# A change to a kernel

A Trainium2 kernel in raw Bass. Each change is traced through the code before it is run; then its result is given, and at the end why.

## The inputs

From the reference program:

~~~python
kernel_name = 'mk_gps_d1_gnn_r8_ea4e23'
~~~

The reference program's inputs, by name, type and shape:

~~~text
x: float32 [12500, 256]
src: int32 [212500]
dst: int32 [212500]
edge_weight: float32 [212500]
L0_gnn_weight: float32 [256, 256]
L0_mix_Wqkv: float32 [768, 256]
L0_mix_ln1_g: float32 [256]
L0_mix_ln1_b: float32 [256]
L0_mix_W1: float32 [256, 256]
L0_mix_b1: float32 [256]
L0_mix_W2: float32 [256, 256]
L0_mix_b2: float32 [256]
L0_mix_ln2_g: float32 [256]
L0_mix_ln2_b: float32 [256]
L0_ffn_attention_mask: float32 [8, 1, 1, 512]
L0_ffn_wr: float32 [256, 1]
L0_ffn_br: float32 [1]
L0_ffn_w1: float32 [256, 1024]
L0_ffn_b1: float32 [1024]
L0_ffn_w2: float32 [1024, 256]
L0_ffn_b2: float32 [256]
~~~

## The kernel

This version passes the check below. Parts that the changes do not touch are left out, as marked.

~~~python
import concourse.bass as bass
from concourse import mybir
from contextlib import ExitStack
import numpy as np
N, C, E, HEADS, HID, NQKV = 12500, 256, 212500, 8, 1024, 768
P = 128
CC = C // P
NT = (N + P - 1) // P
LASTROWS = N - (NT - 1) * P
KEEP = max(1, int(0.5 * N)) - 1
FP = -(-KEEP // (2 * P))
EPS_LN, EPS_ATTN = 1e-5, 1e-6
T = 13
SBE = T * P
NSB = -(-E // SBE)
# ... lines 16 to 18 left out
S = 2 * PC
NPR = PC * P
V = 6
QD = 4
# ... lines 23 to 40 left out
def gps_layer_kernel(nc, x, src, dst, edge_weight, gnn_w, wqkv, ln1_g, ln1_b, w1, b1, w2, b2,
# ... lines 42 to 58 left out
    with ExitStack() as ctx:
# ... lines 60 to 76 left out
        before = sb("before", [P, P], BF16)
        ones_b = sb("ones_b", [P, P], BF16)
        zeros_b = sb("zeros_b", [P, 208], BF16)
        onesf = sb("onesf", [P, P])
# ... lines 81 to 85 left out
        meta = sb("meta", [P, 4], I32)
# ... lines 87 to 99 left out
        firstb = sb("firstb", [P, NSB], I32)
# ... lines 101 to 103 left out
        rs = sb("rs", [P, G])
        nb = sb("nb", [P, G])
        rz = sb("rz", [P, 2 * HEADS])
        tk = sb("tk", [P, 8])
        tki = tk[:, :].bitcast(I32)
# ... lines 109 to 119 left out
        def part(at, *shape, of=acc):
# ... lines 121 to 144 left out
        rsrc, rdst, rew, fbkt, floc, fdrel = (part(k * SBE, SBE) for k in range(6))
# ... lines 146 to 150 left out
        wraw = part(at + 2 * SBE, 10, C)
        tabl = part(at, 16, NSB)
        w1b = part(at + 2 * SBE + 10 * C, CC, C)
        bcmp = part(at + 16 * NSB, GJ, NT)
        at += QD * SBE
        prod_h = [half(a, SBE, acc, F16) for a in (at, at + SBE // 2, 5 * SBE, 5 * SBE + SBE // 2)]
        wmixs = part(at, 2 * CC * C)
        at += SBE
        wT = part(at, SBE)
# ... lines 160 to 162 left out
        pairs = part(at, NSB)
# ... lines 164 to 171 left out
        x_g = [part(0, G, C, of=node), part(0, G, C, of=mb)]
        r1t = part(G * C, 2, C, of=node)
        zrow = part(G * C + 2 * C, 2 * RW, of=node)
# ... lines 175 to 181 left out
        gw_s = part(3456, CC, C, of=mb)
# ... lines 183 to 187 left out
        xnT_b = [part(k * C, C) for k in range(2)]
        eq, rq, ek, rk, kk = (part((2 + 2 * k) * C, 2, C) for k in range(5))
        vext = part(12 * C, 2, CC, P + 1)
        qTb = [part((15 + 2 * k) * C, 2, C) for k in range(2)]
# ... lines 192 to 196 left out
        qTm, xnb, xb, x1, x1T, hT = (part(2 * C * k, 2, C, of=node) for k in range(6))
        sums = part(0, KB, 2 * C, of=node)
        ohw = part(0, 2, BT * P, of=mb)
        gb_row = mb[0:1, 1024:1024 + GJ * P].bitcast(I32)
        vec2 = part(2048, 2, C, of=mb)
        FB2, WR = range(2)
        wts, idx, place, rstd = (part(2560 + k * NT, NT, of=mb) for k in range(4))
        mv = part(2560 + 4 * NT, NT, 2, of=mb)
        scr = part(2560 + 6 * NT, 4 * NT, of=mb)
        ohb = half(2560 + 10 * NT, 4 * NT, mb).rearrange("p (k n) -> p k n", k=4)
        newt_t = part(2560 + 12 * NT, 3, NT, of=mb)
        bits = part(2560 + 15 * NT, 16, 6, of=mb).bitcast(I32)
        x3 = [node[:, 0:GC], tabs[:, 2 * CC * HID:2 * CC * HID + GC]]
        prod = rowflat[:, 0:2 * GC].rearrange("p (s t c) -> p s t c", s=2, t=G)
        x3T, fo, base, fy = (part(4 * C * k, 2, 2 * C) for k in range(4))
        xc = [part(16 * C + s * 2 * RW, 2, RW) for s in range(2)]
        fhT = rowflat[:, 0:2 * 8 * 2 * P].rearrange("p (s m r) -> p s m r", s=2, m=HID // P)
        ps = ctx.enter_context(nc.psum_tensor("ps", [P, 8, 512], F32))
        HT, TRI, SLOT, TPX, SUPP = 0, 1, 2, 6, 7
        PRM, TP, MSG, KVA, QPS, KVPS = 0, 1, 2, 4, 5, 6
        POS = 256
# ... lines 218 to 221 left out
        (raw_ready, tab_mm, tab_read, viol_ready, viol_mm, flag_ready) = (sem(n) for n in (
            "raw_ready", "tab_mm", "tab_read", "viol_ready", "viol_mm", "flag_ready"))
# ... lines 224 to 229 left out
        (slotr_ready, slot_tr, slots_done, g_ready, cs_mm, d_ready, delta_mm, first_ready, first_mm) = (
            sem(n) for n in ("slotr_ready", "slot_tr", "slots_done", "g_ready", "cs_mm", "d_ready", "delta_mm",
                             "first_ready", "first_mm"))
# ... lines 233 to 254 left out
        (qT_in, xnb_in, x_in, t_mm, x1_ready, x1T_mm, x1T_ready, h_mm, h_ready, y_mm, mix_done) = (sem(n) for n in (
            "qT_in", "xnb_in", "x_in", "t_mm", "x1_ready", "x1T_mm", "x1T_ready", "h_mm", "h_ready", "y_mm",
            "mix_done"))
        fw_in, w_in, w2_in, t_read, xnb_read, xb_ready, y_left = (sem(n) for n in (
            "fw_in", "w_in", "w2_in", "t_read", "xnb_read", "xb_ready", "y_left"))
# ... lines 260 to 282 left out
        NA = NT // 2
        FRONT, BACK = 0, 2
# ... lines 285 to 290 left out
        def blocks_of_main(eng, step, chain=None, mixed=0, attention=True):
# ... lines 292 to 297 left out
            step(h0, 1, mix=0, front=True)
            step(h0 + 1, 0, mix=1, front=True, mid=True)
            step(h0 + 1, 1, mix=2, front=True, mid=True, back=True)
            turns = (NA - 4) // 2
            with eng.Fori(0, turns) as g:
                if chain is not None:
                    chain.enter(g, 2 * mixed)
                for k in range(2):
                    step(g + h0 + 2, k, mix=2 * g + 3 + k, front=True, mid=True, back=True)
# ... lines 307 to 309 left out
            while b < NSB:
                if m < NA + 2:
                    step(b // 2, b % 2, mix=m, front=m < NA, mid=m <= NA, back=True)
# ... lines 313 to 318 left out
        def _(sp):
# ... lines 320 to 367 left out
            def stage_out(s, g, i, more):
# ... lines 369 to 371 left out
                if more:
                    sp.wait_ge(xn_out[s], 16 * (i + 1))
                    sp.sem_inc(passed, 1)
                    more(s, g + 2)
# ... lines 376 to 379 left out
            def head_step(i, more, first=False):
                for s in range(2):
# ... lines 382 to 386 left out
                    stage_out(s, 2 * i + s, i, more)
# ... lines 388 to 402 left out
            sp.wait_ge(first_ready, 2)
            def window(i, k):
                first = sp.value_load(firstb[0:1, ds(i, 1)], min_val=0, max_val=N - 1)
# ... lines 406 to 419 left out
            def x_back(m, last=False):
                sp.dma_start(xb[:, 0, :], x[ds(2 * P * m, P), :]).then_inc(x_in, 16)
                if last:
                    sp.dma_start(xb[0:LASTROWS, 1, :], x[(NT - 1) * P:N, :]).then_inc(x_in, 16)
                else:
                    sp.dma_start(xb[:, 1, :], x[ds(2 * P * m + P, P), :]).then_inc(x_in, 16)
            def step(h, k, att=None, last_att=False, mix=None, front=False, mid=False, back=False):
# ... lines 427 to 431 left out
                more = mix is not None and front and not (isinstance(mix, int) and mix == NA - 1)
# ... lines 433 to 435 left out
                if more:
                    sp.wait_ge(t_mm, mix + 1)
                    qT_load(mix + 1)
# ... lines 439 to 459 left out
                if more:
                    sp.wait_ge(xnb_read, mix + 1)
                    xnb_load(mix + 1)
                if mid:
                    sp.wait_ge(mix_done, MIX0 + 2 * (mix - 1))
                    x_back(mix - 1, isinstance(mix, int) and mix == NA)
# ... lines 466 to 469 left out
            sp.wait_ge(flag_ready, 2)
            sp.sem_inc(cleared_first, FIRST0)
            early = sp.value_load(meta[0:1, 3:4], min_val=1, max_val=CLEARS)
# ... lines 473 to 491 left out
            steps = sp.value_load(meta[0:1, 1:2], min_val=1, max_val=NGMAX // RG + 1)
# ... lines 493 to 532 left out
        def _(pool):
# ... lines 534 to 545 left out
            g.memset(onesf[:, :], 1.0).then_inc(iotas, 1)
# ... lines 547 to 573 left out
            pool.wait_ge(flag_ready, 2)
            pool.wait_ge(first_ready, 2)
            pool.wait_ge(clear_ok, 1)
            wide = pool.value_load(meta[0:1, 2:3], min_val=0, max_val=NSB)
            def step(h, k, att=None, last_att=False, mix=None, front=False, mid=False, back=False):
                i = 2 * h + k
                first = isinstance(i, int) and i == 0
                pool.wait_ge(pos_ready, i + 1)
                pool.wait_ge(meta_out, i + 1)
                pool.wait_ge(ds_out, i + 1)
                if isinstance(i, int) and i == MIDSB:
                    pool.wait_ge(clear_ok, 2)
                pool.sem_inc(passed, 1)
                with pool.If(wide > 0):
                    g.tensor_tensor(dsg[:, :], dslot[:, k, :], firstb[:, ds(i, 1)].to_broadcast([P, S]),
                                    ALU.add).then_inc(dsg_ready, 1)
                    pool.wait_ge(dsg_ready, i + 1)
                    pool.wait_ge(row_ready, ROW0 + PC * (i + 1))
                    pool.sem_inc(passed, 1)
                    for s in range(S):
                        r = rowbuf[:, S * k + s, 0:C]
                        g.indirect_dma_start(g3[:, :], None, sup_d,
                                             bass.IndirectOffsetOnAxis(dsg[:, s:s + 1].bitcast(U32), 0)).then_inc(gath, 16)
                        pool.wait_ge(gath, 16 * (S * i + s + 1))
                        pool.sem_inc(passed, 1)
                        g.tensor_tensor(r, g3[:, 0:C], g3[:, C:2 * C], ALU.add).then_inc(gadd, 1)
                        pool.wait_ge(gadd, 2 * (S * i + s) + 1)
                        pool.sem_inc(passed, 1)
                        g.tensor_tensor(r, r, g3[:, 2 * C:3 * C], ALU.add).then_inc(gadd, 1)
                        pool.wait_ge(gadd, 2 * (S * i + s) + 2)
                        pool.sem_inc(passed, 1)
                for c in range(PC):
                    pool.wait_ge(row_ready, ROW0 + PC * i + c + 1)
                    pool.sem_inc(passed, 1)
                    g.indirect_dma_start(pairs_d, bass.IndirectOffsetOnAxis(posu[:, PC * k + c:PC * k + c + 1], 0),
                                         rowbuf[:, S * k + 2 * c:S * k + 2 * c + 2, :].rearrange("p a b -> p (a b)"),
                                         None).then_inc(scat[k], 16)
# ... lines 611 to 617 stand in the diff
                                        ALU.add).then_inc(xb_ready, 1)
            step(0, 0)
            step(0, 1)
            with pool.Fori(1, NA // 2) as h:
                for k in range(2):
                    step(h, k)
            blocks_of_main(pool, step, attention=False)
            pool.sem_inc(acc_done, ACC0)
            pool.wait_ge(gb_in, 16)
            g.iota(bits[:, :, :], [[2, 16], [0, 6]], base=0, channel_multiplier=0).then_inc(bits_ready, 1)
            pool.wait_ge(mix_done, MIX0 + 2 * NA)
            steps = pool.value_load(meta[0:1, 1:2], min_val=1, max_val=NGMAX // RG + 1)
            with pool.Fori(0, steps) as i:
                for k in range(KB):
                    for h in range(2):
                        group = RG * i + 2 * k + h
                        at = pool.value_load(gb_row[0:1, ds(group + 1, 1)], min_val=0, max_val=(NT - 1) * C)
                        pool.wait_ge(sums_ready, SUM0 + KB * i + k + 1)
                        pool.wait_ge(acc_done, ACC0 + group)
                        g.tensor_tensor(acc[:, ds(at, C)], acc[:, ds(at, C)], sums[:, k, h * C:(h + 1) * C],
                                        ALU.add).then_inc(acc_done, 1)
            def sort_rows(i, s, first=False):
                pool.wait_ge(sel_ready, (G + 3) * (2 * i + s + 1))
                pool.sem_inc(passed, 1)
                for t in range(G):
                    g.indirect_dma_start(rows_d, bass.IndirectOffsetOnAxis(posu[:, s * G + t:s * G + t + 1], 0),
                                         rowbuf[:, s * G + t, :], None).then_inc(sel_out[s], 16)
                if not first:
                    pool.wait_ge(sel_out[1 - s], 16 * G * (i + s))
                    pool.sem_inc(sel_left, 1)
            pool.sem_inc(sel_left, SEL0)
            pool.sem_inc(fo_free, FO0)
            sort_rows(0, 0, first=True)
            sort_rows(0, 1)
            with pool.Fori(1, NG // 2) as i:
# ... lines 653 to 670 left out
            with pool.Fori(0, FP // 2) as i:
                for s in range(2):
                    base_fetch(2 * i + s + 1, 1 - s)
                    rows_out(2 * i + s, s)
            rows_out(FP - 1, 0)
            pool.wait_ge(fo_out, 32 * FP)
        @block.tensor
        def _(pe):
            mm, tp = nc.tensor.matmul, nc.tensor.transpose
            pe.sem_inc(exp_mm, EXP0)
            pe.sem_inc(kv_acc, KVACC0)
            pe.sem_inc(grp_mm, GRP0)
            pe.sem_inc(slot_mm, SLOT0)
            pe.sem_inc(ht_mm, HT0)
            pe.wait_ge(consts, 7)
            pe.wait_ge(iotas, 8)
            def blocks(job, items):
                if job >= 8:
                    pe.wait_ge(tab_read, job - 7)
                for k, a in enumerate(items):
                    last = tp(ps[:, job % 8, k * P:(k + 1) * P], a, ident[:, :])
                last.then_inc(tab_mm, 1)
            pe.wait_ge(wraw_in, 112)
            for job, (rows, c) in enumerate((([0, 1, 2, 3], 0), ([4, 5], 0), ([0, 1, 2, 3], 1), ([4, 5], 1))):
                blocks(job, [wraw[:, r, c * P:(c + 1) * P] for r in rows])
            for job, at in ((4, 6), (5, 8)):
                blocks(job, [wraw[:, at + r, c * P:(c + 1) * P] for c in range(CC) for r in range(2)])
            for k, tab in enumerate((fbkt, floc, rew, fdrel)):
                if k == 2:
                    pe.wait_ge(ew_in, 48)
                else:
                    pe.wait_ge(raw_ready, (2, 4, 0, 6)[k])
                for q in range(4):
                    n = min(4, T - 4 * q)
# ... lines 705 to 715 stand in the diff
                        last = mm(ps[:, SLOT + b, 208 * u:208 * u + 208], zeros_b[:, 0:P], zeros_b[:, :],
                                  start=start and u == 0, stop=stop and u == 1)
                return last
            def kv_bounds(start, stop):
                for u in range(2):
                    last = mm(ps[:, KVA, u * (P + 1):(u + 1) * (P + 1)], zeros_b[:, 0:P], zeros_b[:, 0:P + 1],
                              start=start and u == 0, stop=stop and u == 1)
                return last
            slot_bounds(True, False)
            def heads(j, par):
                pe.wait_ge(ohT_ready, QD * (j + 1))
                pe.wait_ge(scan_done, j)
                for t in range(T):
                    last = mm(ps[:, HT, :], ident_h, ohT[:, QD * par:QD * (par + 1), t * P:(t + 1) * P],
                              start=t == 0, stop=t == T - 1)
                last.then_inc(ht_mm, 1)
            def bases(j):
                pe.wait_ge(pairs_ready, j + 1)
                pe.wait_ge(bias_ready, j)
                mm(ps[:, TRI, 0:QD], tri, small[:, 2, :], start=True, stop=True).then_inc(tri_mm, 1)
            def slots(j, k):
                pe.wait_ge(prod_made, 2 * QD + QD * j + k + 1)
                pe.sem_inc(passed, 1)
                for b in range(4):
                    last = mm(ps[:, SLOT + b, 0:416], onecol[:, ds(P - 1 - (QD * j + k), P)],
                              prod_h[k][:, 416 * b:416 * (b + 1)], start=False, stop=False)
                last.then_inc(slot_mm, 1)
            def xn_transpose(i, s, t):
                n = 2 * G * i + G * s + t
                pe.wait_ge(xn_ready, n + 1)
                pe.wait_ge(xnT_ready, XNT0 + n)
                for c in range(CC):
                    last = tp(ps[:, TPX, c * P:(c + 1) * P], x_g[s][:, t, c * P:(c + 1) * P], ident[:, :])
                last.then_inc(tr_mm, 1)
            def support(i, s, t):
                n = 2 * G * i + G * s + t
                if t + 1 < G:
                    xn_transpose(i, s, t + 1)
                pe.wait_ge(xnT_ready, XNT0 + n + 1)
                pe.wait_ge(sup_ready, SUP0 + n)
                for c in range(CC):
                    last = mm(ps[:, SUPP, 0:C], xnT_g[s][:, t, c * P:(c + 1) * P], gw_s[:, c, :],
                              start=c == 0, stop=c == CC - 1)
                last.then_inc(sup_mm, 1)
            def quad(j, par, more=True, tile=lambda k: None):
                if more:
# ... lines 762 to 772 stand in the diff
                    xn_transpose(i, s, 0)
                    quad(4 * i + 2 * s, 0, tile=lambda k: support(i, s, k))
                    quad(4 * i + 2 * s + 1, 1, tile=lambda k: support(i, s, QD + k) if QD + k < G else None)
            for j in range(2 * NG, NQ):
                quad(j, j % 2, more=j + 1 < NQ)
            slot_bounds(False, True).then_inc(slot_mm, 1)
            pe.wait_ge(g_ready, 2)
            mm(ps[:, HT, 0:NT], tabl[:, 0, :], tabl[:, 1, 0:NT], start=True, stop=True)
            mm(ps[:, HT, P:P + 1], tri, gcol[:, :], start=True, stop=True).then_inc(cs_mm, 1)
            pe.wait_ge(g_ready, 3)
            mm(ps[0:1, HT, P + 1:P + 2], tabl[:, 13, 0:1], onesf[:, 0:1], start=True, stop=True).then_inc(cs_mm, 1)
            pe.wait_ge(slotr_ready, 4)
            for q in range(4):
                for r in range(min(4, T - 4 * q)):
                    last = tp(ps[:, SLOT + q, r * P:(r + 1) * P], slotr[:, (4 * q + r) * P:(4 * q + r + 1) * P], ident[:, :])
                last.then_inc(slot_tr, 1)
            pe.wait_ge(d_ready, 1)
            mm(ps[:, TRI, 0:NSB], tabl[:, 2, :], tabl[:, 3, :], start=True, stop=True).then_inc(delta_mm, 1)
            pe.wait_ge(slots_done, 4)
            pe.wait_ge(del_ready, 1)
            pe.wait_ge(sup_ready, SUP0 + NT)
            kv_bounds(True, False)
            def perm(i):
                pe.wait_ge(rhs_ready, i + 1)
                for t in range(T):
                    last = mm(ps[:, PRM, 0:S * V], ohp[:, t, :], rhs[:, t, :, :].rearrange("p s v -> p (s v)"),
                              start=t == 0, stop=t == T - 1)
                last.then_inc(perm_mm, 1)
            def rows_transpose(i, k):
                pe.wait_ge(drel_ready, i + 1)
                tp(ps[0:S, TP, 0:P], wl[:, k, :, 2], ident[:, :]).then_inc(drelT_mm, 1)
            def positions(i):
                pe.wait_ge(g_made, i + 1)
                pe.sem_inc(passed, 1)
                q = ps[:, TP, POS:POS + 3 * PC]
                mm(q, ident_b[:, :], qtab[:, :, :].rearrange("p c v -> p (c v)"), start=True, stop=False)
                for c in range(PC):
                    last = mm(ps[:, TP, POS + 3 * c:POS + 3 * c + 3], gq[:, c * P:(c + 1) * P],
                              delt[:, ds(i, 1), :].rearrange("p a v -> p (a v)"), start=False, stop=c == PC - 1)
                last.then_inc(pos_mm, 1)
            def expand(h, k, c):
# ... lines 814 to 820 left out
                for u in range(2):
                    s = 2 * c + u
                    for v in range(3):
                        last = mm(ps[:, MSG + (k + c) % 2, u * C:(u + 1) * C], oht[:, s * P:(s + 1) * P],
                                  win[:, k, v * C:(v + 1) * C], start=v == 0, stop=v == 2)
                last.then_inc(exp_mm, 1)
            def qkv(h, k, n, u):
                pe.wait_ge(xnTb_in[u], 16 * (2 * h + k + 1))
                pe.wait_ge(elu_a, 5 * n + 7)
                for m in range(CC):
                    for c in range(CC):
                        last = mm(ps[:, QPS, u * C + m * P:u * C + (m + 1) * P], wqkvT[:, c, m * P:(m + 1) * P],
                                  xnT_b[u][:, c * P:(c + 1) * P], start=c == 0, stop=c == CC - 1)
                last.then_inc(q_mm, 1)
                for c in range(CC):
                    last = mm(ps[:, KVPS + u, :], xnT_b[u][:, c * P:(c + 1) * P], wqkvT[:, c, C:3 * C],
                              start=c == 0, stop=c == CC - 1)
                last.then_inc(kv_mm, 1)
            def kv_sum(n, u):
                pe.wait_ge(elu_v, ELUV0 + 3 * n + 3)
                pe.wait_ge(elu_a, ELUA0 + 5 * n + 5)
                for c in range(CC):
                    last = mm(ps[:, KVA, c * (P + 1):(c + 1) * (P + 1)], kk[:, u, c * P:(c + 1) * P],
                              vext[:, u, c, :], start=False, stop=False)
                last.then_inc(kv_acc, 1)
            def attend(m):
                pe.wait_ge(qT_in, 16 * (m + 1))
                pe.wait_ge(t_read, 2 * m + 2)
                for u in range(2):
                    for c in range(CC):
                        last = mm(ps[:, TPS + u, c * (P + 4):(c + 1) * (P + 4)], qTm[:, u, c * P:(c + 1) * P],
# ... lines 852 to 861 left out
            def mlp_up(m):
                pe.wait_ge(x1T_ready, m + 1)
                for o in range(CC):
                    for c in range(CC):
                        last = mm(ps[:, HPS, o * C:(o + 1) * C], w1T[:, c, o * P:(o + 1) * P], x1T[:, c, :],
                                  start=c == 0, stop=c == CC - 1)
                last.then_inc(h_mm, 1)
            def mlp_down(m):
                pe.wait_ge(h_ready, H0 + 2 * (m + 1))
                pe.wait_ge(y_left, m + 1)
                for u in range(2):
                    for o in range(CC):
                        mm(ps[:, YPS, u * C:(u + 1) * C], hT[:, o, u * P:(u + 1) * P], w2T[:, o, :],
                           start=o == 0, stop=False)
                    for c in range(CC):
                        mm(ps[:, YPS, u * C + c * P:u * C + (c + 1) * P], x1T[:, c, u * P:(u + 1) * P], diag_g1[:, c, :],
                           start=False, stop=False)
                    last = mm(ps[:, YPS, u * C:(u + 1) * C], onesf[0:1, :], vec[0:1, B2, :], start=False, stop=True)
                last.then_inc(y_mm, 1)
            def step(h, k, att=None, last_att=False, mix=None, front=False, mid=False, back=False):
# ... lines 882 to 887 left out
                if front:
                    if static and mix == 0:
# ... lines 890 to 892 left out
                    attend(mix)
                expand(h, k, 0)
                if mid:
                    x1_transpose(mix - 1)
# ... lines 897 to 903 left out
                if mid:
                    mlp_up(mix - 1)
# ... lines 906 to 914 left out
                if mid:
                    mlp_down(mix - 1)
# ... lines 917 to 935 left out
            pe.wait_ge(mix_done, MIX0 + 2 * NA)
            pe.wait_ge(row_ready, ROW0 + PC * NSB)
            steps = pe.value_load(meta[0:1, 1:2], min_val=1, max_val=NGMAX // RG + 1)
            with pe.Fori(0, steps) as i:
                for k in range(KB):
                    pe.wait_ge(r_in[k], 16 * (i + 1))
                    pe.wait_ge(sums_ready, KB * i + k + 1)
                    for h in range(2):
                        grp = RG * i + 2 * k + h
                        for t in range(2):
                            pe.wait_ge(ohw_ready, 2 * grp + t + 1)
                            s = 2 * h + t
                            last = mm(ps[:, GRP + k, h * C:(h + 1) * C], ohw[:, k % 2, s * P:(s + 1) * P],
                                      rowbuf[:, BT * k + s, 0:C], start=t == 0, stop=t == 1)
                        last.then_inc(grp_mm, 1)
            with pe.Fori(0, 16) as i:
                pe.wait_ge(cnt_ready, i + 1)
                mm(ps[:, 0, 0:3], ones_b[:, :], cntb[:, :], start=True, stop=True).then_inc(cnt_mm, 1)
            pe.wait_ge(cnt_ready, 17)
            mm(ps[:, 0, 0:NT], ones_b[:, :], ohb[:, 0, 0:NT], start=True, stop=True)
            mm(ps[:, 1, 0:NT], ones_b[:, :], ohb[:, 1, 0:NT], start=True, stop=True)
            mm(ps[:, 2, 0:NT], before[:, :], ohb[:, 1, 0:NT], start=True, stop=True).then_inc(cnt_mm, 1)
            pe.wait_ge(cnt_ready, 18)
            mm(ps[:, 3, 0:NT], ones_b[:, :], ohb[:, 2, 0:NT], start=True, stop=True)
            mm(ps[:, 3, NT:2 * NT], before[:, :], ohb[:, 2, 0:NT], start=True, stop=True).then_inc(cnt_mm, 1)
# ... lines 961 to 970 left out
            def ffn_up(i, s):
                pe.wait_ge(x3T_ready, XT0 + i + 1)
                for m in range(HID // P):
                    pe.wait_ge(fh_ready, 8 * i + m + 1)
                    for c in range(CC):
                        last = mm(ps[:, 2 + m % 2, 0:C], fw1_s[:, c, m * P:(m + 1) * P],
                                  x3T[:, s, c * 2 * P:(c + 1) * 2 * P], start=c == 0, stop=c == CC - 1)
                    last.then_inc(fh_mm, 1)
            def ffn_down(i, s, first=False):
# ... lines 980 to 982 left out
                for u in range(2):
                    for m in range(HID // P):
                        last = mm(ps[:, 4 + s, u * C:(u + 1) * C], fhT[:, s, m, u * P:(u + 1) * P], fw2_s[:, m, :],
# ... lines 986 to 1001 left out
        def _(act):
# ... lines 1003 to 1035 left out
            def normalise(i, s):
                act.wait_ge(norm_ready, 2 * i + s + 1)
                for t in range(G):
                    A(x_g[s][:, t, :], x_g[s][:, t, :], ACT.Identity, scale=rs[:, t:t + 1],
# ... lines 1040 to 1059 left out
            def group(i, s, more=True):
# ... lines 1061 to 1066 left out
                if more:
# ... lines 1068 to 1074 left out
            for s in range(2):
                group(NG // 2 - 1, s, more=s == 0)
# ... lines 1077 to 1107 left out
            def step(h, k, att=None, last_att=False, mix=None, front=False, mid=False, back=False):
                i = 2 * h + k
                more = not isinstance(i, int) or i + 2 < NSB
# ... lines 1111 to 1116 left out
                if more:
# ... lines 1118 to 1120 left out
                if mid:
                    act.wait_ge(x1T_mm, mix)
# ... lines 1123 to 1126 left out
                if more:
# ... lines 1128 to 1130 left out
                if mid:
                    act.wait_ge(h_mm, mix)
# ... lines 1133 to 1140 left out
                if front:
                    act.wait_ge(norm_ready, NORM0 + mix + 1)
                    for u in range(2):
                        A(x1[:, u, :], y2[:, u, :], ACT.Identity, scale=rs[:, FRONT + u:FRONT + u + 1],
# ... lines 1145 to 1161 left out
            act.wait_ge(mix_done, MIX0 + 2 * NA)
            steps = act.value_load(meta[0:1, 1:2], min_val=1, max_val=NGMAX // RG + 1)
# ... lines 1164 to 1188 left out
        def _(dve):
# ... lines 1190 to 1213 left out
            v.memset(one[:, :], 1.0).then_inc(passed, 1)
            v.tensor_scalar(notlast[:, :], lane[:, :], float(NSB - 1), None, ALU.is_lt).then_inc(passed, 1)
            v.sem_inc(prod_made, 2 * QD)
            v.sem_inc(elu_v, ELUV0)
            v.sem_inc(mix_done, MIX0)
            v.sem_inc(y_left, 1)
            v.sem_inc(t_read, TREAD0)
            dve.wait_ge(src_in, 48)
            si = rsrc.bitcast(I32)
            v.tensor_scalar(fbkt.bitcast(I32), si, 7, None, ALU.logical_shift_right).then_inc(raw_ready, 1)
            dve.wait_ge(raw_ready, 1)
            v.tensor_copy(fbkt, fbkt.bitcast(I32)).then_inc(raw_ready, 1)
            v.tensor_scalar(floc.bitcast(I32), si, P - 1, None, ALU.bitwise_and).then_inc(raw_ready, 1)
            dve.wait_ge(raw_ready, 2)
            v.tensor_copy(browr, fbkt).then_inc(browr_ready, 1)
            dve.wait_ge(raw_ready, 3)
            v.tensor_copy(floc, floc.bitcast(I32)).then_inc(raw_ready, 1)
            dve.wait_ge(dst_in, 48)
            di = rdst.bitcast(I32)
            v.tensor_tensor(fdrel, di, di[:, 0:1].to_broadcast([P, SBE]), ALU.subtract).then_inc(raw_ready, 1)
            v_link(v.tensor_copy(d0f[:, :], di[:, 0:1]))
            dve.wait_ge(raw_ready, 5)
            v.tensor_scalar(fdrel[96:P, ETAIL:SBE], fdrel[96:P, ETAIL:SBE], notlast[96:P, 0:1], None,
                            ALU.mult).then_inc(raw_ready, 1)
            dve.wait_ge(raw_ready, 6)
            chain.inc(v.tensor_reduce(tk[:, 1:2], fdrel, AX.X, ALU.max))
            chain.inc(v.tensor_reduce(tk[:, 2:3], fdrel, AX.X, ALU.min))
            chain.wait()
            v_link(v.tensor_scalar(tk[:, 1:2], tk[:, 1:2], float(P - 1), None, ALU.is_gt))
            v_link(v.tensor_scalar(tk[:, 2:3], tk[:, 2:3], 0.0, None, ALU.is_lt))
            v.tensor_tensor(tk[:, 0:1], tk[:, 1:2], tk[:, 2:3], ALU.max).then_inc(viol_ready, 1)
            v.tensor_scalar(pball[:, :], ident[:, :], d0f[:, 0:1], None, ALU.mult).then_inc(first_ready, 1)
            v_link(v.memset(qtab[:, :, :], 0.0))
            v_link(v.tensor_copy(qtab[:, :, 0], lane[:, 0:1].to_broadcast([P, PC])))
# ... lines 1248 to 1257 stand in the diff
                v.tensor_scalar(ohT[:, QD * par + k, :], browb[:, k, :], lane[:, 0:1], None,
                                ALU.is_equal).then_inc(ohT_ready, 1)
            def quad_counts(j):
                dve.wait_ge(ht_mm, HT0 + j + 1)
                dve.wait_ge(rts_ready, QD * j)
                v.tensor_tensor_scan(buf[:, 1:QD * P + 1], one[:, 0:1].to_broadcast([P, QD * P]), ps[:, HT, :], 0.0,
                                     ALU.mult, ALU.add).then_inc(scan_done, 1)
                dve.wait_ge(scan_done, j + 1)
                lo = buf[:, 0:QD * P].rearrange("p (k e) -> p k e", k=QD)[:, :, 0]
                hi = buf[:, 1:QD * P + 1].rearrange("p (k e) -> p k e", k=QD)[:, :, P - 1]
                cnt, twos = small[:, 0, :].bitcast(I32), small[:, 1, :].bitcast(I32)
                v_link(v.scalar_tensor_tensor(cnt, hi, 1.0, lo, ALU.add, ALU.subtract))
                v_link(v.tensor_scalar(twos, cnt, 1, None, ALU.logical_shift_right))
                v.tensor_copy(small[:, 2, :], twos).then_inc(pairs_ready, 1)
                v.tensor_copy(pairs[:, ds(QD * j, QD)], twos).then_inc(passed, 1)
            def quad_bases(j):
                dve.wait_ge(tri_mm, j + 1)
                lo = buf[:, 0:QD * P].rearrange("p (k e) -> p k e", k=QD)[:, :, 0]
                v.tensor_copy(pball[:, ds(QD * j, QD)], ps[:, TRI, 0:QD]).then_inc(passed, 1)
                v.scalar_tensor_tensor(small[:, 3, :], ps[:, TRI, 0:QD], 2.0, lo, ALU.mult,
                                       ALU.subtract).then_inc(bias_ready, 1)
            def quad_slots(j, par):
                for k in range(QD):
                    dve.wait_ge(rts_ready, QD * j + k + 1)
                    dve.wait_ge(slot_mm, QD * j + k + 1)
                    v.tensor_tensor(prod_h[k].rearrange("p (t e) -> p t e", t=T),
                                    ohT[:, QD * par + k, :].rearrange("p (t e) -> p t e", t=T),
                                    rts[:, par, k, :].unsqueeze(1).to_broadcast([P, T, P]),
                                    ALU.mult).then_inc(prod_made, 1)
            def quad(j, par, left=NQ):
                quad_slots(j, par)
                if left > 1:
                    quad_counts(j + 1)
                if left > 2:
                    for k in range(QD):
                        bucket_rows(j + 2, par, k)
                if left > 1:
                    quad_bases(j + 1)
            def group_norm(i, s):
                dve.wait_ge(xg_in[s], 32 * (i + 1))
                for t in range(G):
                    chain.inc(v.bn_stats(stats[:, t, :], x_g[s][:, t, :]))
                chain.wait()
                dve.sem_inc(passed, 1)
                for t in range(G):
                    chain.inc(v.bn_aggr(mvs[:, t, :], stats[:, t, :]))
                chain.wait()
                if not (isinstance(i, int) and 2 * i + s == 0):
                    dve.wait_ge(xn_ready, G * (2 * i + s))
                inv_sqrt(mvs[:, :, 1], rs[:, :], newt[:, 0, 0:G], newt[:, 1, 0:G])
                v.scalar_tensor_tensor(nb[:, :], mvs[:, :, 0], -1.0, rs[:, :], ALU.mult, ALU.mult).then_inc(norm_ready, 1)
            dve.wait_ge(wraw_in, 112)
            dve.wait_ge(consts, 7)
            for r in range(CC):
                chain.inc(v.tensor_tensor(w1b[:, r, :], wraw[:, 6 + r, :], vec[:, DIAG, :], ALU.mult))
            chain.inc(v.tensor_tensor(vec[0:1, B2, :], vec[0:1, B2, :], vec[0:1, DIAG, :], ALU.add))
            chain.wait()
            v_link(v.tensor_reduce(b1_more[:, :], w1b, AX.X, ALU.add))
            v_link(v.tensor_tensor(b1_c[:, :], b1_c[:, :], b1_more[:, :], ALU.add))
            for c in range(CC):
                v_link(v.tensor_scalar(diag_g1[:, c, :], ident[:, :], g1_c[:, c:c + 1], None, ALU.mult))
            dve.wait_ge(wmix_out, 16)
            dve.wait_ge(tab_mm, 6)
            for j in range(2):
                for k in range(QD):
                    bucket_rows(j, j, k)
            dve.wait_ge(tab_read, 6 + 4)
            dve.wait_ge(tab_mm, 6 + 4)
            v_link(v.memset(dupA, 0.0))
            for d in range(1, T):
# ... lines 1328 to 1333 stand in the diff
            dve.wait_ge(tab_mm, TAB)
            with dve.Fori(0, NG // 2 - 1) as i:
                chain.enter(i, 2 * (2 * G + NEWTON + 4))
                for s in range(2):
                    quad(4 * i + 2 * s, 0)
                    group_norm(i + s, 1 - s)
                    quad(4 * i + 2 * s + 1, 1)
            chain.leave(NG // 2 - 1)
            for j in range(2 * NG - 4, NQ):
                if j == 2 * NG - 3:
                    group_norm(NG // 2 - 1, 1)
                quad(j, j % 2, left=NQ - j)
            incl, before_b, tot, runs, xm, dlt, d1, d2 = (tabl[:, k, :] for k in (1, 0, 4, 5, 6, 7, 3, 8))
            grp = tabl[:, 9, 0:1]
            shift = tabl[:, 2, :]
            cs = tabl[:, 10, 0:NT]
            dve.wait_ge(slot_mm, SLOT0 + NSB + 1)
            v_link(v.tensor_tensor_scan(runs, one[:, 0:1].to_broadcast([P, NSB]), pairs, 0.0, ALU.mult, ALU.add))
            v_link(v.tensor_scalar(grp.bitcast(I32), runs[:, NSB - 1:NSB], float(GP - 1), None, ALU.add))
            v_link(v.tensor_scalar(grp.bitcast(I32), grp.bitcast(I32), 7, None, ALU.logical_shift_right))
            v_link(v.tensor_copy(gcol[:, :], grp.bitcast(I32)))
            v.tensor_scalar(before_b, onesf[:, :], gcol[:, 0:1], None, ALU.mult).then_inc(g_ready, 1)
            v.tensor_scalar(incl, cols[:, :], lane[:, 0:1], None, ALU.is_ge).then_inc(g_ready, 1)
            v_link(v.tensor_copy(xm.bitcast(I32), cols[:, :]))
            v_link(v.tensor_scalar(xm.bitcast(I32), xm.bitcast(I32), DUMPS - 1, None, ALU.bitwise_and))
            v_link(v.tensor_copy(xm, xm.bitcast(I32)))
            v_link(v.tensor_scalar(xm, xm, float(NDUMP), float(DUMPP - LEAST), ALU.mult, ALU.add))
            v_link(v.tensor_scalar(d2[:, 0:1], real[:, :], -1.0, 1.0, ALU.mult, ALU.add))
            v_link(v.tensor_scalar(xm, xm, d2[:, 0:1], None, ALU.mult))
            v_link(v.tensor_scalar(shift, cols[:, :], -1.0, lane[:, 0:1], ALU.add, ALU.is_equal))
            v_link(v.tensor_tensor(shift, ident[:, :], shift, ALU.subtract))
            dve.wait_ge(cs_mm, 1)
            v_link(v.tensor_copy(cs, ps[:, HT, 0:NT]))
            v_link(v.tensor_scalar(tk[:, 3:4], cs[:, NT - 1:NT], float(GS), float(GS), ALU.mult, ALU.add))
            v_link(v.tensor_scalar(pf_row[:, 0:NT], cs[0:1, :], float(GS), None, ALU.mult))
            v_link(v.tensor_scalar(pf_row[:, NT:], cols[0:1, 0:RG - 1], float(GS), tk[0:1, 3:4], ALU.mult, ALU.add))
# ... lines 1370 to 1376 left out
            v_link(v.tensor_scalar(meta[0:1, 3:4], early_b[0:1, :], float(CLEARS - 1), 1.0, ALU.mult, ALU.add))
            v_link(v.tensor_scalar(lastg[0:1, :], early_b[0:1, :], -1.0, 1.0, ALU.mult, ALU.add))
            v_link(v.tensor_scalar(pf_late, pf_row, lastg[0:1, 0:1], None, ALU.mult))
            v.sem_inc(flag_ready, 1)
            v_link(v.tensor_copy(meta[:, 0:1], cs[:, NT - 1:NT]))
            v_link(v.tensor_scalar(meta[:, 1:2], cs[:, NT - 1:NT], float(RG - 1), None, ALU.add))
            v_link(v.tensor_scalar(meta[:, 1:2], meta[:, 1:2], 3, None, ALU.logical_shift_right))
# ... lines 1384 to 1404 left out
            v_link(v.tensor_copy(dlt.bitcast(I32), ps[:, TRI, 0:NSB]))
# ... lines 1406 to 1435 left out
            def places(i, k):
                dve.wait_ge(pos_mm, i + 1)
                v.tensor_reduce(posf[:, :], ps[:, TP, POS:POS + 3 * PC].rearrange("p (c v) -> p c v", v=3), AX.X,
# ... lines 1439 to 1464 left out
                for u in range(2):
                    chain.inc(v.bn_stats(stats[:, a + u, :], src2[u]))
                chain.wait()
                dve.sem_inc(passed, 1)
                for u in range(2):
                    chain.inc(v.bn_aggr(mvs[:, a + u, :], stats[:, a + u, :]))
                chain.wait()
            def norm_factors(a, n):
                inv_sqrt(mvs[:, a:a + n, 1], rs[:, a:a + n], newt[:, 0, a:a + n], newt[:, 1, a:a + n])
            def attention(m):
                dve.wait_ge(t_mm, m + 1)
                den = ps[:, TPS:TPS + 2, 0:CC * (P + 4)].rearrange("p u (c f) -> p u c f", c=CC)
                for u in range(2):
                    chain.inc(v.tensor_scalar(rz[:, 8 * u:8 * u + 8].rearrange("p (c h) -> p c h", c=CC),
                                              den[:, u, :, P:P + 4], EPS_ATTN, None, ALU.add))
                chain.wait()
                v_link(v.reciprocal(rz[:, :], rz[:, :]))
                dve.wait_ge(x1_ready, X10 + 2 * m)
                for u in range(2):
                    v.tensor_tensor(
                        y2[:, u, :].rearrange("p (c h d) -> p c h d", c=CC, d=32),
                        den[:, u, :, 0:P].rearrange("p c (h d) -> p c h d", d=32),
                        rz[:, 8 * u:8 * u + 8].rearrange("p (c h) -> p c h", c=CC).unsqueeze(3).to_broadcast(
                            [P, CC, 4, 32]), ALU.mult).then_inc(t_read, 1)
                dve.wait_ge(t_read, TREAD0 + 2 * (m + 1))
                dve.wait_ge(xnb_in, 16 * (m + 1))
                v.tensor_tensor(y2, y2, xnb, ALU.add).then_inc(xnb_read, 1)
                dve.wait_ge(xnb_read, m + 1)
                norm_stats(FRONT, [y2[:, u, :] for u in range(2)])
            def rows_y(u):
                return ps[:, YPS, u * C:(u + 1) * C]
            def second_stats(m):
                dve.wait_ge(y_mm, m + 1)
                norm_stats(BACK, [rows_y(u) for u in range(2)])
# ... lines 1499 to 1515 stand in the diff
                static = isinstance(i, int)
# ... lines 1517 to 1522 stand in the diff
                    sorted_meta(i + 2, k)
                if left > 1:
                    dve.wait_ge(pos_mm, i + 1)
# ... lines 1526 to 1539 stand in the diff
                if att is not None:
                    elu(2 * att, 0, k, h)
                if left > 1:
                    dve.wait_ge(drb_in[1 - k], 16 * (h + 1 + k))
                    dve.wait_ge(exp_mm, EXP0 + PC * i + 4)
                    rows_one_hot(1 - k, 0, 8).then_inc(ohtA_ready, 1)
                if att is not None:
                    elu(2 * att + 1, 1, k, h)
# ... lines 1548 to 1553 stand in the diff
            for i in range(2):
                sorted_meta(i, i)
                prepare(i + 1)
                if i == 0:
                    pair_runs(0)
            dve.wait_ge(drb_in[0], 16)
            rows_one_hot(0, 0, 8).then_inc(ohtA_ready, 1)
            places(0, 0)
            dve.wait_ge(w_in, 16 * 6)
            blocks_of_main(dve, step, chain, MIXED)
            dve.wait_ge(exp_mm, EXP0 + PC * NSB)
            steps = dve.value_load(meta[0:1, 1:2], min_val=1, max_val=NGMAX // RG + 1)
            with dve.Fori(0, steps) as i:
                for k in range(KB):
                    dve.wait_ge(r_in[k], 16 * (i + 1))
                    dve.wait_ge(grp_mm, RG * i + 2 * k + 6)
                    for s in range(BT):
                        r = BT * k + s
                        v.tensor_scalar(ohw[:, k % 2, s * P:(s + 1) * P], cols[:, :], rowbuf[:, r, C + 1:C + 2],
                                        rowbuf[:, r, C:C + 1], ALU.is_equal, ALU.mult).then_inc(ohw_ready, 1)
            dve.wait_ge(acc_done, ACC0 + RG * steps)
            dve.sem_inc(passed, 1)
            dve.wait_ge(bits_ready, 1)
            units = newt[:, :, :].rearrange("p a b -> p (a b)")[:, 0:6].bitcast(I32)
            for k, unit in enumerate((1, 2, 3, 1, 3, 1)):
                v_link(v.memset(units[:, k:k + 1], unit))
            v_link(v.tensor_tensor(bits[:, :, :], units.unsqueeze(1).to_broadcast([P, 16, 6]), bits[:, :, :],
                                   ALU.logical_shift_left))
            dve.wait_ge(w2_in, 32)
            wr_ = vec2[:, WR:WR + 1, :].to_broadcast([P, G, C])
            with dve.Fori(0, NG // 2) as i:
                chain.enter(i, 2 * (2 * G + 1))
                for s in range(2):
                    n = 2 * i + s
                    for t in range(G):
# ... lines 1589 to 1601 left out
            v_link(v.tensor_reduce(tk[:, 5:6], vec2[:, WR, :], AX.X, ALU.add))
            v_link(v.tensor_scalar(scr[:, 0:NT], mv[:, :, 0], tk[:, 5:6], None, ALU.mult))
# ... lines 1604 to 1639 left out
            v_link(v.tensor_scalar(gt, wm, tk[:, 3:4], None, ALU.is_gt))
            v.tensor_scalar(eqm, wm, tk[:, 3:4], None, ALU.is_equal).then_inc(cnt_ready, 1)
            dve.wait_ge(cnt_mm, 17)
            v_link(v.tensor_reduce(tk[:, 4:5], ps[:, 0, 0:NT], AX.X, ALU.add))
            v_link(v.tensor_scalar(tk[:, 4:5], tk[:, 4:5], -1.0, float(KEEP), ALU.mult, ALU.add))
# ... lines 1645 to 1657 left out
            v_link(v.tensor_scalar(a, a, tk[:, 4:5], None, ALU.is_lt))
# ... lines 1659 to 1715 left out
        self.before, self.n, self.i, self.per = self.n, 0, i, per
# ... lines 1717 to 1743 left out
~~~

## The check

Each version is built for the chip and then run in the instruction-level simulator with its race detector on. The run must end, and the outputs must be finite and agree with the reference within bounds. A version can fail by a data race, a semaphore race, a deadlock, NaN or inf, wrong values, a read of memory that it has not written, or a refusal by the build. The simulator fills memory that was never written with NaN and refuses most reads of bytes that still belong to an earlier tile.

## Change 1, to the kernel above

~~~diff
--- before.py
+++ after.py
@@ -611,7 +611,7 @@
                     if c == 2 and not first:
                         pool.wait_ge(scat[1 - k], 16 * PC * (h + k))
                         pool.sem_inc(rows_left, 1)
-                    if c == 3 and back:
+                    if c == 0 and back:
                         pool.wait_ge(x_in, 32 * (mix - 1))
                         pool.sem_inc(passed, 1)
                         g.tensor_tensor(xb, xb, vec[:, LN2B:LN2B + 1, :].to_broadcast([P, 2, C]),
@@ -705,11 +705,9 @@
                     blocks(6 + 4 * k + q, [tab[:, (4 * q + r) * P:(4 * q + r + 1) * P] for r in range(n)])
             pe.wait_ge(tab_read, TAB)
             pe.wait_ge(viol_ready, 1)
-            mm(ps[0:1, TRI, 0:1], tk[:, 0:1], onesf[:, 0:1], start=True, stop=True).then_inc(viol_mm, 1)
-            pe.wait_ge(flag_ready, 1)
+            mm(ps[0:1, TRI, POS:POS + 1], tk[:, 0:1], onesf[:, 0:1], start=True, stop=True).then_inc(viol_mm, 1)
             pe.wait_ge(first_ready, 1)
             mm(ps[:, TRI, 0:NSB], onesf[:, :], pball[:, :], start=True, stop=True).then_inc(first_mm, 1)
-            pe.wait_ge(first_ready, 2)
             def slot_bounds(start, stop):
                 for b in range(4):
                     for u in range(2):
@@ -762,11 +760,13 @@
                     heads(j + 1, 1 - par)
                 for k in range(QD):
                     slots(j, k)
+                    if k == QD - 1 and more:
+                        bases(j + 1)
                     tile(k)
-                if more:
-                    bases(j + 1)
             pe.wait_ge(w_in, 16 * 6)
             heads(0, 0)
+            pe.wait_ge(first_ready, 2)
+            pe.wait_ge(flag_ready, 1)
             bases(0)
             with pe.Fori(0, NG // 2) as i:
                 for s in range(2):
@@ -1248,10 +1248,6 @@
             v_link(v.tensor_scalar(qtab[:, :, 1], cols[:, 0:PC], float(P), None, ALU.mult))
             v_link(v.memset(buf[:, 0:1], 0.0))
             v_link(v.tensor_scalar(real[:, :], lane[:, :], float(NT), None, ALU.is_lt))
-            dve.wait_ge(viol_mm, 1)
-            v.tensor_copy(meta[0:1, 2:3], ps[0:1, TRI, 0:1]).then_inc(flag_ready, 1)
-            dve.wait_ge(first_mm, 1)
-            v.tensor_copy(firstb[:, :], ps[:, TRI, 0:NSB]).then_inc(first_ready, 1)
             def bucket_rows(j, par, k):
                 dve.wait_ge(browb_in[k], 16 * (j + 1))
                 dve.wait_ge(ht_mm, j + 1)
@@ -1328,6 +1324,10 @@
                 same = dupe[:, d:T, :]
                 v_link(v.tensor_tensor(same, bktA[:, d:T, :], bktA[:, 0:T - d, :], ALU.is_equal))
                 v_link(v.tensor_tensor(dupA[:, d:T, :], dupA[:, d:T, :], same, ALU.add))
+            dve.wait_ge(viol_mm, 1)
+            v.tensor_copy(meta[0:1, 2:3], ps[0:1, TRI, POS:POS + 1]).then_inc(flag_ready, 1)
+            dve.wait_ge(first_mm, 1)
+            v.tensor_copy(firstb[:, :], ps[:, TRI, 0:NSB]).then_inc(first_ready, 1)
             quad_counts(0)
             quad_bases(0)
             group_norm(0, 0)
@@ -1499,17 +1499,19 @@
             def first_factors(m):
                 v.scalar_tensor_tensor(nb[:, FRONT:FRONT + 2], mvs[:, FRONT:FRONT + 2, 0], -1.0, rs[:, FRONT:FRONT + 2],
                                        ALU.mult, ALU.mult).then_inc(norm_ready, 1)
-            def second_norm(m):
+            def second_norm(m, part):
                 rows = [acc[:, ds(2 * C * m + C * u, C)] for u in range(2)]
+                if part == 1:
+                    dve.wait_ge(xb_ready, m + 1)
+                    for u in range(2):
+                        v.scalar_tensor_tensor(rows[u], rows[u], rs[:, BACK + u:BACK + u + 1], xb[:, u, :],
+                                               ALU.mult, ALU.add).then_inc(mix_done, 1)
+                    return
                 for u in range(2):
                     chain.inc(v.scalar_tensor_tensor(rows[u], rows_y(u), mvs[:, BACK + u, 0:1], vec[:, LN2G, :],
                                                      ALU.subtract, ALU.mult))
                 chain.wait()
                 v.sem_inc(y_left, 1)
-                dve.wait_ge(xb_ready, m + 1)
-                for u in range(2):
-                    v.scalar_tensor_tensor(rows[u], rows[u], rs[:, BACK + u:BACK + u + 1], xb[:, u, :],
-                                           ALU.mult, ALU.add).then_inc(mix_done, 1)
             MIXED = 3 + 4 + 4 + NEWTON + 2
             def step(h, k, att=None, last_att=False, mix=None, front=False, mid=False, back=False):
                 i = 2 * h + k
@@ -1517,6 +1519,9 @@
                 left = NSB if not static else NSB - i
                 dve.wait_ge(exp_mm, EXP0 + PC * i)
                 rows_one_hot(k, 8, S).then_inc(ohtB_ready, 1)
+                if back:
+                    second_stats(mix - 2)
+                    second_norm(mix - 2, 0)
                 if left > 2:
                     dve.wait_ge(meta_out, i + 1)
                     dve.wait_ge(ds_out, i + 1)
@@ -1526,14 +1531,10 @@
                     pair_runs(i + 1)
                 if front:
                     attention(mix)
-                if back:
-                    second_stats(mix - 2)
                 if front or back:
                     norm_factors(FRONT if front else BACK, 2 * (front + back))
                 if front:
                     first_factors(mix)
-                if back:
-                    second_norm(mix - 2)
                 if left > 3:
                     dve.wait_ge(perm_mm, i + 3)
                     prepare(i + 3)
@@ -1548,6 +1549,8 @@
                 if left > 1:
                     dve.wait_ge(rows_left, i + 2)
                     places(i + 1, 1 - k)
+                if back:
+                    second_norm(mix - 2, 1)
                 if last_att:
                     kv_blocks()
             prepare(0)
~~~

### Trace

1. The hunks, in order:
- Pool `step`: the `xb += LN2B` add moves from `c == 3` to `c == 0` (`x_in`, `xb_ready`, `rows_left`).
- PE: the violation count goes to `ps[0:1, TRI, POS:POS + 1]`. The waits `flag_ready >= 1` before the first-node matmul and `first_ready >= 2` after it go.
- PE `quad`: `bases(j + 1)` moves ahead of the last `tile(k)`.
- PE: `first_ready >= 2` and `flag_ready >= 1` are waited for after `heads(0, 0)`.
- DVE: the copies to `meta` and `firstb` move below the duplicate loop, and the first reads TRI at POS.
- DVE: `second_norm` is split. Part 0 with `second_stats` runs early in `step`; part 1 runs after `places`.

2. Pool add. With `back`, `x_in >= 32 * (mix - 1)` needs the loads of `x_back(0)` to `x_back(mix - 2)`, at 32 each. At mix=2 that is 32, from `x_back(0)`, issued in SP's step with mix=1. At mix=3 it is 64, from `x_back(1)`, issued with mix=2 after `mix_done >= MIX0 + 2`. That value comes from `second_norm(0, 1)` in DVE's step with mix=2. Can it cycle? DVE in step i waits `rows_left >= i + 2`, which Pool raises at c=2 of step i, now behind the add. The add needs SP's load from the previous step, which needs DVE's part 1 of the previous step. Each edge goes back one step, so no cycle shows in the printed lines. SP lines 466 to 469 are left out and are not judged.

3. Are the bytes of `xb` safe? SP reloads it only after `mix_done`, raised by the part 1 instructions that read it. Pool adds after the full DMA count, and DVE reads after `xb_ready >= m + 1`. The Trainium skill says the full DMA increment means the data has landed. Closed by `sp.wait_ge(mix_done, MIX0 + 2 * (mix - 1))`.

4. `second_norm` part 0. At mix=2, `second_stats(0)` waits `y_mm >= 1`. PE issues `mlp_down(0)` in its mix=1 step; that waits `y_left >= 1`, the initial value. At mix=3, `mlp_down(1)` in PE's mix=2 step waits `y_left >= 2`, raised by part 0 of DVE's mix=2 step. That part waits only for `y_mm >= 1`, so there is no cycle. In the last back step (mix = NA + 1) the wait is `y_mm >= NA`, met by `mlp_down(NA - 1)` in the mix=NA step.

Part 0 needs the means in `mvs`, and `norm_stats` ends with `chain.wait()`. It does not need `rs`. Its rows are closed by `chain.wait()` before `y_left` rises.

5. Part 1 reads `rs[:, BACK + u]` and the rows. `norm_factors` has run earlier in the same step; a middle mix writes indices 0 to 3 and a back-only step writes 2 to 3. Nothing printed between there and part 1 writes BACK: first factors use FRONT, and `places` writes `posf`. The next `norm_factors` comes after part 1 and behind the `chain.wait()` of the next `norm_stats`. The chained instructions are only reordered, so `MIXED` still matches. The body of `inv_sqrt` is left out; its old consumer stood directly behind it or behind `first_factors`, so more distance takes away no order.

6. `quad`. `bases(j + 1)` needs `pairs_ready >= j + 2` and `bias_ready >= j + 1`. DVE issues `quad_counts(j + 1)` after `quad_slots(j)`. For j=0 its `ht_mm` wait needs `heads(1)`, issued before the slots of quad 0. Its `rts_ready >= 4` was already needed for the fourth product, which PE's `slots(0, 3)` awaited. No tile work feeds that chain. TRI is free of the previous reads by `bias_ready >= j + 1`. At j = NQ - 1, `more` is false and no bases are issued. This closes without a cycle.

7. Early PE sequence. NSB = ceil(212500 / 1664) = 128, so the first-node result covers TRI bytes 0 to 511. The violation word is column 256, bytes 1024 to 1027, in the same 2 KiB bank. The bytes do not overlap, and a later `start=True` clears bits, not data, so the value at column 256 survives. `slot_bounds` writes banks 2 to 5 after `tab_read >= TAB`. `heads(0, 0)` writes bank 0. Both moved PE waits precede `bases(0)`, which overwrites TRI columns 0 to 3, so `firstb` is read first. `pball` is read by the matmul before `quad_bases(0)` rewrites it, by `dve.wait_ge(first_mm, 1)`.

8. Does the relocation deadlock? DVE's `viol_ready` and first `first_ready` increments stand far above the moved copies. PE can issue both matmuls without the copies, and `heads(0, 0)` needs only `ohT` from `bucket_rows(0, ...)`, which also precedes them. No printed line makes those earlier producers wait for `flag_ready`. Pool and SP wait for it much later.

9. Is TRI accessed by two engines at once? PE now runs:
`mm(ps[0:1, TRI, POS:POS + 1], ...).then_inc(viol_mm, 1)`
`pe.wait_ge(first_ready, 1)`
`mm(ps[:, TRI, 0:NSB], ...).then_inc(first_mm, 1)`.
`first_ready` became 1 at the `pball` write on DVE, long before. DVE runs:
`dve.wait_ge(viol_mm, 1)`
`v.tensor_copy(meta[0:1, 2:3], ps[0:1, TRI, POS:POS + 1]).then_inc(flag_ready, 1)`
`dve.wait_ge(first_mm, 1)`.
The copy is released by the first matmul alone, and its wait for the second comes after it. The old `pe.wait_ge(flag_ready, 1)` kept PE out of TRI until the copy was done; it now stands after the second matmul.

10. Can another edge close this? The waits between the copy's old place and its new one, the chain's own apart, are `wraw_in`, `consts`, `wmix_out`, `tab_mm`, `tab_read >= 10` and those in `bucket_rows` (`browb_in`, `ht_mm >= j + 1`). The `tab_*` waits concern jobs PE finishes before either matmul, and the initial HT0 increment has to cover the first two bucket calls. None names `first_mm`. In the other direction PE awaits nothing that follows the copy. So the PE write to partitions 0 to 127 and the DVE read of partition 0 are unordered in bank 1, quadrant 0.

The Trainium skill's PSUM page says such a pair collides even at disjoint columns of the bank, that hardware does not arbitrate, and that the guard goes by bank and quadrant, not by address. Using column 256 separates bytes only. DVE's long duplicate loop may put the copy later in time, but duration is not an order.

11. Weighing. The main-loop changes close on `y_left`, `mix_done`, `xb_ready` and the chain; the quad move closes on `bias_ready`. What stays open is the unordered DVE read and PE write of bank TRI, met in the prologue before any other candidate. It is possible on some schedules rather than certain on all, and a detector looking only at bytes or actual overlap in time would let it through. The forecast is a data race by PSUM bank conflict, with real doubt left for a pass.

Verdict before the run: it fails with a data race (chance of passing: 40 in 100).

### Result

The version failed with a data race.

~~~text
PsumBankConflict: PSUM bank conflict (core 0): DVE READ(ps) and the earlier PE WRITE(ps) both use PSUM bank 1, partitions 0-31, and nothing orders them: the earlier instruction is PE instruction #74 and engine DVE is only synchronized with PE instructions through #73.
Prior Instruction I-12004 :  PE Matmult wait:S[first_ready]>=1 out=[dt.float32@ps_set+512:[[4096, 128], [1, 128]]] in=[dt.float32@pball_set:[[128, 128], [1, 128]], dt.float32@onesf_set:[[128, 128], [1, 128]]] start_tensor_calc=True stop_tensor_calc=True tile_size=(128, 128) tile_position=(0, 0)  update:S[first_mm]++1
Current Instruction I-19283 : DVE TensorCopy wait:S[viol_mm]>=1 out=[dt.int32@meta_set+2:[[4, 1], [1, 1]]] in=[dt.float32@ps_set+768:[[4096, 1], [1, 1]]]  update:S[flag_ready]++1
~~~

## Trying a fix

Steps 9 and 10 found it: PE instruction #74 is the first-node matmul (ps_set+512), and the DVE copy at ps_set+768 waits only for viol_mm, through #73. The copy must also follow first_mm; PE's early matmuls can stay.

~~~diff
--- before.py
+++ after.py
@@ -1326,6 +1326,6 @@
                 v_link(v.tensor_tensor(dupA[:, d:T, :], dupA[:, d:T, :], same, ALU.add))
             dve.wait_ge(viol_mm, 1)
+            dve.wait_ge(first_mm, 1)
             v.tensor_copy(meta[0:1, 2:3], ps[0:1, TRI, POS:POS + 1]).then_inc(flag_ready, 1)
-            dve.wait_ge(first_mm, 1)
             v.tensor_copy(firstb[:, :], ps[:, TRI, 0:NSB]).then_inc(first_ready, 1)
             quad_counts(0)
~~~

Both copies now follow both matmuls, and bases(0) still waits for both copies, so TRI has one user at a time. PE needs neither copy before first_mm, so no cycle arises. Column 256 keeps its data through the second start, as HT's cs does between its two matmuls. What remains is a fault hidden in the reordered main loop, above all in left-out lines; a pass is likelier than not. Chance of passing: 80 in 100.

The patched version passed the check.

The pass confirms that with `first_mm` awaited ahead of both copies nothing else in the change trips the check; the patched version was not run on a chip. The patch cures the fault and keeps every hunk of the change. It gives up the overlap of the flag copy with the first-node matmul. The wait for `viol_mm` is now implied by the next one and adds no order. No hunk was tested alone.

## Why change 1 failed

Before the change, `pe.wait_ge(flag_ready, 1)` protected these lines: the second matmul into `TRI` could not start before the copy of the first one's result had ended.

The rule that decides is order per bank and quadrant, from the Trainium skill's PSUM page. By that page, accesses of two engines to one bank and quadrant that overlap in time raise `PSUM_COLLISION` even at disjoint columns, and colliding reads mostly return wrong data. A chip is exposed when the two meet; whether the long DVE loop keeps them apart was not measured.

The trace in hindsight. The real cause was reached, and steps 9 and 10 decided it and hold.

The result settles the doubt in step 11 about a detector that looks only at bytes or overlap in time: this one asks for an order. Step 10 assumed that the unseen HT0 covers the first bucket calls, and step 5 left the body of `inv_sqrt` open. Step 2 is too broad in saying that each edge goes back one step: DVE's wait for `rows_left` and SP's wait for `mix_done` stay within one step. Only the add's wait for `x_in` goes back one, which is enough against that cycle. Step 5 passes over the two chained writes and the `chain.wait()` that stood between `norm_factors` and the old read of `rs[:, BACK + u]`; the change moves them ahead of `norm_factors`. Its conclusion does not need them, since `group_norm` reads `rs` directly after `inv_sqrt`. The patched version keeps the moves that steps 2 to 6 judged, and it passed with them.

To carry over. When a wait between two matmuls into one PSUM bank is removed, check that each VectorE or ScalarE access to a bank and quadrant that they write is still ordered before or after each of the two; separate columns do not replace that order.
